# Bias-strip loading spread over the projection and self-attention loops: per-group strip loads with a wait per head group

A Trainium2 kernel in raw Bass, reviewed for correctness before it was run.

## The reference

~~~python
import numpy as np
import jax
import jax.numpy as jnp
def _softmax(x, axis=-1):
    return jax.nn.softmax(x, axis=axis)
def _gelu(x):
    return jax.nn.gelu(x, approximate=True)
def _silu(x):
    return jax.nn.silu(x)
def _sigmoid(x):
    return jax.nn.sigmoid(x)
def _layernorm(x, axis=-1, eps=1e-05):
    m = jnp.mean(x, axis=axis, keepdims=True)
    v = jnp.var(x, axis=axis, keepdims=True)
    return (x - m) / jnp.sqrt(v + eps)
def _scatter_add(tgt, idx, src, axis=0):
    return tgt.at[idx].add(src)
def _segment_sum(src, seg, n):
    return jax.ops.segment_sum(src, seg, n)
kernel_name = 'mk_decoder_postln_d1_seqx_r4_3c7790'
def setup_inputs(seed: int=0):
    np.random.seed(seed)
    _w = jnp.asarray
    def _rec_inputs():
        import jax
        import jax.numpy as jnp
        _rk = jax.random.key(seed)
        x = 7.22e-05 + 1 * jax.random.normal(jax.random.fold_in(_rk, 1), (4, 1024, 256), jnp.float32)
        _lenS = 1024 - jax.random.randint(jax.random.fold_in(_rk, 7), (4,), 0, max(1, 1024 // 4) + 1, jnp.int32)
        _lenS2 = 77 - jax.random.randint(jax.random.fold_in(_rk, 8), (4,), 0, max(1, 77 // 4) + 1, jnp.int32)
        _ctx_768P = jax.random.normal(jax.random.fold_in(_rk, 11), (4, 16, 192), jnp.float32)
        _ctx_768c = jax.random.dirichlet(jax.random.fold_in(_rk, 511), 0.3 * jnp.ones((16,), jnp.float32), (4, 77))
        _ctx_768t = jnp.einsum('bsk,bkd->bsd', _ctx_768c, _ctx_768P)
        _ctx_768t = _ctx_768t * jax.lax.rsqrt(jnp.mean(jnp.square(_ctx_768t)) + 1e-12) * 0.953939
        ctx_768 = 2.09791e-05 + 1.00001 * (_ctx_768t + 0.3 * jax.random.normal(jax.random.fold_in(_rk, 611), (4, 77, 192), jnp.float32))
        _validS = jnp.arange(1024)[None, :] < _lenS[:, None]
        _validS2 = jnp.arange(77)[None, :] < _lenS2[:, None]
        _causal = jnp.tril(jnp.ones((1024, 1024), dtype=bool))
        mask_BxS_bk0 = jnp.logical_not(jnp.broadcast_to(_validS[:, :], (4, 1024)))
        return (x, ctx_768, mask_BxS_bk0)
    x, ctx_768, mask_BxS_bk0 = _rec_inputs()
    def _L0_attn_setup():
        import jax, jax.numpy as jnp
        import numpy as np
        DIM = 256
        HEADS = 16
        HEAD_DIM = DIM // HEADS
        NUM_FILTERS = 4
        NUM_TAPS = 101
        RES = 128
        def _fir_fft(c, sig):
            R = sig.shape[0]
            L = R + c.shape[0] - 1
            out = jnp.fft.ifft(jnp.fft.fft(sig, n=L) * jnp.fft.fft(c, n=L)).real
            return out[:R]
        key = jax.random.key(seed)
        ks = jax.random.split(key, 5)
        B, S = (2, 512)
        x = jax.random.normal(ks[0], (B, S, DIM), dtype=jnp.float32)
        Wqkv = jax.random.normal(ks[1], (3 * DIM, DIM), dtype=jnp.float32) * DIM ** (-0.5)
        Wout = jax.random.normal(ks[2], (DIM, DIM), dtype=jnp.float32) * DIM ** (-0.5)
        Wpos = jax.random.normal(ks[3], (HEADS, NUM_FILTERS), dtype=jnp.float32) * 0.5
        coeffs = jax.random.normal(ks[4], (NUM_FILTERS, NUM_TAPS), dtype=jnp.float32) * 0.05
        return {'x': x, 'Wqkv': Wqkv, 'Wout': Wout, 'Wpos': Wpos, 'coeffs': coeffs}
    _L0_attn_all = _L0_attn_setup()
    _L0_attn_in = {k: v for k, v in _L0_attn_all.items() if k in ('Wqkv', 'Wout', 'Wpos', 'coeffs')}
    del _L0_attn_all
    def _L0_xattn_setup():
        import jax, jax.numpy as jnp
        import numpy as np
        NUM_HEADS = 16
        key = jax.random.key(seed)
        k1, k2, k3, k4, k5 = jax.random.split(key, 5)
        B, N, C = (4, 512, 256)
        N2, Cy = (256, 192)
        x = jax.random.normal(k1, (B, N, C), dtype=jnp.float32)
        y = jax.random.normal(k2, (B, N2, Cy), dtype=jnp.float32)
        pad_mask = jax.random.randint(k3, (B, N), 0, 2).astype(jnp.bool_)
        Wq = jax.random.normal(k4, (C, C), dtype=jnp.float32) * C ** (-0.5)
        Wkv = jax.random.normal(k5, (2 * C, Cy), dtype=jnp.float32) * Cy ** (-0.5)
        return {'x': x, 'y': y, 'pad_mask': pad_mask, 'Wq': Wq, 'Wkv': Wkv}
    _L0_xattn_all = _L0_xattn_setup()
    _L0_xattn_in = {k: v for k, v in _L0_xattn_all.items() if k in ('Wq', 'Wkv')}
    del _L0_xattn_all
    def _L0_ffn_setup():
        import jax, jax.numpy as jnp
        import numpy as np
        DIM = 256
        HID = 512
        E = 8
        K = 2
        R = 16
        B_, S_ = (2, 256)
        def _lora_in(xf, W, b, A, B):
            base = jnp.einsum('td,ehd->teh', xf, W)
            low = jnp.einsum('ter,ehr->teh', jnp.einsum('td,erd->ter', xf, A), B)
            return base + low + b
        def _lora_out(g, W, b, A, B):
            base = jnp.einsum('teh,edh->ted', g, W)
            low = jnp.einsum('ter,edr->ted', jnp.einsum('teh,erh->ter', g, A), B)
            return base + low + b
        key = jax.random.key(seed)
        ks = jax.random.split(key, 14)
        n = lambda k, shape, scale: jax.random.normal(k, shape, jnp.float32) * scale
        inp = {'x': jax.random.normal(ks[0], (B_, S_, DIM), jnp.float32), 'Wg': n(ks[1], (E, DIM), DIM ** (-0.5)), 'W1': n(ks[2], (E, HID, DIM), DIM ** (-0.5)), 'b1': jnp.zeros((E, HID), jnp.float32), 'A1': n(ks[3], (E, R, DIM), DIM ** (-0.5)), 'B1': n(ks[4], (E, HID, R), 0.01), 'W2': n(ks[5], (E, DIM, HID), HID ** (-0.5)), 'b2': jnp.zeros((E, DIM), jnp.float32), 'A2': n(ks[6], (E, R, HID), HID ** (-0.5)), 'B2': n(ks[7], (E, DIM, R), 0.01), 'W3': n(ks[8], (E, HID, DIM), DIM ** (-0.5)), 'b3': jnp.zeros((E, HID), jnp.float32), 'A3': n(ks[9], (E, R, DIM), DIM ** (-0.5)), 'B3': n(ks[10], (E, HID, R), 0.01)}
        return inp
    _L0_ffn_all = _L0_ffn_setup()
    _L0_ffn_in = {k: v for k, v in _L0_ffn_all.items() if k in ('Wg', 'W1', 'b1', 'A1', 'B1', 'W2', 'b2', 'A2', 'B2', 'W3', 'b3', 'A3', 'B3')}
    del _L0_ffn_all
    return {'x': x, 'ctx_768': ctx_768, 'mask_BxS_bk0': mask_BxS_bk0, 'L0_attn_Wqkv': _L0_attn_in['Wqkv'], 'L0_attn_Wout': _L0_attn_in['Wout'], 'L0_attn_Wpos': _L0_attn_in['Wpos'], 'L0_attn_coeffs': _L0_attn_in['coeffs'], 'L0_xattn_Wq': _L0_xattn_in['Wq'], 'L0_xattn_Wkv': _L0_xattn_in['Wkv'], 'L0_ffn_Wg': _L0_ffn_in['Wg'], 'L0_ffn_W1': _L0_ffn_in['W1'], 'L0_ffn_b1': _L0_ffn_in['b1'], 'L0_ffn_A1': _L0_ffn_in['A1'], 'L0_ffn_B1': _L0_ffn_in['B1'], 'L0_ffn_W2': _L0_ffn_in['W2'], 'L0_ffn_b2': _L0_ffn_in['b2'], 'L0_ffn_A2': _L0_ffn_in['A2'], 'L0_ffn_B2': _L0_ffn_in['B2'], 'L0_ffn_W3': _L0_ffn_in['W3'], 'L0_ffn_b3': _L0_ffn_in['b3'], 'L0_ffn_A3': _L0_ffn_in['A3'], 'L0_ffn_B3': _L0_ffn_in['B3']}
def reference(x, ctx_768, mask_BxS_bk0, L0_attn_Wqkv, L0_attn_Wout, L0_attn_Wpos, L0_attn_coeffs, L0_xattn_Wq, L0_xattn_Wkv, L0_ffn_Wg, L0_ffn_W1, L0_ffn_b1, L0_ffn_A1, L0_ffn_B1, L0_ffn_W2, L0_ffn_b2, L0_ffn_A2, L0_ffn_B2, L0_ffn_W3, L0_ffn_b3, L0_ffn_A3, L0_ffn_B3):
    import jax
    import jax.numpy as jnp
    def _L0_attn_ref(x, Wqkv, Wout, Wpos, coeffs):
        import jax, jax.numpy as jnp
        import numpy as np
        DIM = 256
        HEADS = 16
        HEAD_DIM = DIM // HEADS
        NUM_FILTERS = 4
        NUM_TAPS = 101
        RES = 128
        def _fir_fft(c, sig):
            R = sig.shape[0]
            L = R + c.shape[0] - 1
            out = jnp.fft.ifft(jnp.fft.fft(sig, n=L) * jnp.fft.fft(c, n=L)).real
            return out[:R]
        B, S, D = x.shape
        scale = HEAD_DIM ** (-0.5)
        proto = jnp.linspace(0.0, 1.0, RES).astype(x.dtype)
        table = jax.vmap(_fir_fft, in_axes=(0, None))(coeffs, proto).T
        r = jnp.arange(S)
        rel = jnp.abs(r[None, :] - r[:, None]).astype(jnp.float32) / max(S - 1, 1)
        idx = jnp.clip(jnp.round(rel * (RES - 1)).astype(jnp.int32), 0, RES - 1)
        pos_feat = table[idx]
        pos_bias = jnp.einsum('ijf,hf->hij', pos_feat, Wpos)
        qkv = jnp.einsum('bsd,ed->bse', x, Wqkv)
        q, k, v = jnp.split(qkv, 3, axis=-1)
        q = q.reshape(B, S, HEADS, HEAD_DIM)
        k = k.reshape(B, S, HEADS, HEAD_DIM)
        v = v.reshape(B, S, HEADS, HEAD_DIM)
        logits = jnp.einsum('bihd,bjhd->bhij', q, k) * scale + pos_bias[None]
        attn = jax.nn.softmax(logits, axis=-1)
        out = jnp.einsum('bhij,bjhd->bihd', attn, v).reshape(B, S, D)
        return jnp.einsum('bsd,ed->bse', out, Wout)
    def _L0_xattn_ref(x, y, pad_mask, Wq, Wkv):
        import jax, jax.numpy as jnp
        import numpy as np
        NUM_HEADS = 16
        B, N, C = x.shape
        N2 = y.shape[1]
        H = NUM_HEADS
        d = C // H
        scale = d ** (-0.5)
        q = (x @ Wq.T).reshape(B, N, H, d).transpose(0, 2, 1, 3)
        kv = (y @ Wkv.T).reshape(B, N2, 2, H, d).transpose(2, 0, 3, 1, 4)
        k, v = (kv[0], kv[1])
        attn = jnp.einsum('bhnd,bhmd->bhnm', q * scale, k)
        attn = jnp.where(pad_mask[:, None, :, None], attn, jnp.float32(-1000000000.0))
        attn = jax.nn.softmax(attn, axis=-1)
        out = jnp.einsum('bhnm,bhmd->bhnd', attn, v)
        return out.transpose(0, 2, 1, 3).reshape(B, N, C)
    def _L0_ffn_ref(x, Wg, W1, b1, A1, B1, W2, b2, A2, B2, W3, b3, A3, B3):
        import jax, jax.numpy as jnp
        import numpy as np
        DIM = 256
        HID = 512
        E = 8
        K = 2
        R = 16
        B_, S_ = (2, 256)
        def _lora_in(xf, W, b, A, B):
            base = jnp.einsum('td,ehd->teh', xf, W)
            low = jnp.einsum('ter,ehr->teh', jnp.einsum('td,erd->ter', xf, A), B)
            return base + low + b
        def _lora_out(g, W, b, A, B):
            base = jnp.einsum('teh,edh->ted', g, W)
            low = jnp.einsum('ter,edr->ted', jnp.einsum('teh,erh->ter', g, A), B)
            return base + low + b
        orig_shape = x.shape
        xf = x.reshape(-1, x.shape[-1])
        scores = jax.nn.softmax(xf @ Wg.T, axis=-1)
        expert_weights, expert_indices = jax.lax.top_k(scores, K)
        expert_weights = expert_weights / expert_weights.sum(-1, keepdims=True)
        gates = (jax.nn.one_hot(expert_indices, E, dtype=xf.dtype) * expert_weights[..., None]).sum(axis=1)
        h1 = _lora_in(xf, W1, b1, A1, B1)
        h3 = _lora_in(xf, W3, b3, A3, B3)
        g = jax.nn.silu(h1) * h3
        y_e = _lora_out(g, W2, b2, A2, B2)
        y = jnp.einsum('te,ted->td', gates, y_e)
        return y.reshape(orig_shape)
    x = _layernorm(x + _L0_attn_ref(x, L0_attn_Wqkv, L0_attn_Wout, L0_attn_Wpos, L0_attn_coeffs), axis=-1)
    x = _layernorm(x + _L0_xattn_ref(x, ctx_768, mask_BxS_bk0, L0_xattn_Wq, L0_xattn_Wkv), axis=-1)
    x = _layernorm(x + _L0_ffn_ref(x, L0_ffn_Wg, L0_ffn_W1, L0_ffn_b1, L0_ffn_A1, L0_ffn_B1, L0_ffn_W2, L0_ffn_b2, L0_ffn_A2, L0_ffn_B2, L0_ffn_W3, L0_ffn_b3, L0_ffn_A3, L0_ffn_B3), axis=-1)
    return x
_drawn_inputs = setup_inputs
def setup_inputs(seed=0):
    import zlib
    import numpy as np
    out = dict(_drawn_inputs(seed))
    spreads = {'L0_ffn_b1': (0.0, 0.1), 'L0_ffn_b2': (0.0, 0.1), 'L0_ffn_b3': (0.0, 0.1)}
    factors = {'L0_attn_Wpos': 3.149,
     'L0_attn_coeffs': 5.171,
     'L0_ffn_A1': 3.327,
     'L0_ffn_B1': 3.323,
     'L0_ffn_A2': 3.468,
     'L0_ffn_B2': 3.466,
     'L0_ffn_A3': 3.519,
     'L0_ffn_B3': 3.449}
    for name, (base, spread) in spreads.items():
        noise = np.random.default_rng([zlib.crc32(name.encode()), seed]).standard_normal(out[name].shape)
        drawn = base * np.exp(spread * noise) if base else spread * noise
        out[name] = jnp.asarray(drawn.astype(out[name].dtype))
    for name, factor in factors.items():
        out[name] = (out[name] * factor).astype(out[name].dtype)
    return out
~~~

## The kernel before

This version passed the check below.

Parts that the change does not touch are left out, as marked.

~~~python
from contextlib import ExitStack
import numpy as np
import concourse.bass as bass
from concourse import mybir
F32 = mybir.dt.float32
BF16 = mybir.dt.bfloat16
I32 = mybir.dt.int32
U8 = mybir.dt.uint8
ALU = mybir.AluOpType
ACT = mybir.ActivationFunctionType
AXX = mybir.AxisListType.X
RMAX = bass.bass_isa.ReduceOp.max
P = 128
B, S, D = 4, 1024, 256
T = B * S
H, HD = 16, 16
KT = D // P
HG, HPG = 4, 4
SLOTS = 6
ROWS = SLOTS * HD
NORM_ROW = ROWS
CH = 512
NCH = T // CH
JT = S // P
IH = S // CH
STEPS = JT * IH
STRIP = S + (JT - 1) * P
RES, TAPS, NF = 128, 101, 4
Q_PARTS = (0, 0, 0, 1, 1, 2)
K_PARTS = (0, 1, 2, 0, 1, 0)
TINY = 1e-25
def position_tables(nc, io):
    with ExitStack() as ctx:
        def sb(name, shape, dt=F32):
            return ctx.enter_context(nc.sbuf_tensor("pt_" + name, shape, dt))
        def sem(name):
            return ctx.enter_context(nc.semaphore("pt_" + name))
# ... lines 38 to 45 left out
        ps_small = ctx.enter_context(nc.psum_tensor("pt_small", [P, 2, 512], F32))
        ps_line = ctx.enter_context(nc.psum_tensor("pt_ps_line", [H, 4, 512], F32))
# ... lines 48 to 60 left out
            pe.wait_ge(loaded, 64)
            nc.tensor.matmul(ps_small[:TAPS, 0, :H], coeffs[:, :], wpos[:, :], start=True, stop=True).then_inc(mm, 1)
            pe.wait_ge(copied, 1)
            nc.tensor.matmul(ps_small[:RES, 1, :H], ramp[:, :], combined[:, :], start=True, stop=True).then_inc(mm, 1)
            pe.wait_ge(copied, 2)
            for n in range(4):
                last = nc.tensor.matmul(ps_line[:, n, :], table[:, :], onehot[:, n * 512:(n + 1) * 512],
                                        start=True, stop=True)
            last.then_inc(mm, 1)
        @block.vector
        def _(dve):
            dve.wait_ge(mm, 1)
            nc.vector.tensor_copy(combined[:, :], ps_small[:TAPS, 0, :H]).then_inc(copied, 1)
            dve.wait_ge(mm, 2)
            nc.vector.tensor_copy(table[:, :], ps_small[:RES, 1, :H]).then_inc(copied, 1)
            dve.wait_ge(mm, 3)
            flat = ps_line[:, :, :].rearrange("h a b -> h (a b)")
            nc.vector.reduce_max(peak[:, :], flat[:, 0:2 * S - 1], AXX).then_inc(copied, 1)
            dve.wait_ge(copied, 3)
            nc.vector.tensor_scalar(line[:, :], flat, peak[:, 0:1], 4.0, ALU.subtract, ALU.mult).then_inc(copied, 1)
def skew(eng, io, hg):
    lines = bass.AP(io["line"].tensor, hg * HPG * 2 * S + P - 1, [[2 * S, HPG], [-1, P], [1, STRIP]])
    return eng.dma_start(io["strips"][:, hg * HPG:(hg + 1) * HPG, :].rearrange("p h c -> h p c"), lines)
def load_strips(eng, io, strips, hg):
    return eng.dma_start(strips[:, hg, :, :], io["strips"][:, hg * HPG:(hg + 1) * HPG, :])
def project_qkv(nc, io, strips):
    with ExitStack() as ctx:
        def sb(name, shape, dt=F32):
            return ctx.enter_context(nc.sbuf_tensor("qp_" + name, shape, dt))
        def sem(name):
            return ctx.enter_context(nc.semaphore("qp_" + name))
        x = [sb(f"x{i}", [P, KT, CH]) for i in range(2)]
        w = sb("w", [P, KT, 3 * D])
        members = sb("members", [P, 8], BF16)
        parts = [sb(f"parts{u}", [P, 3, CH], BF16) for u in range(4)]
        rest = [sb(f"rest{u}", [P, CH]) for u in range(4)]
        squares = [sb(f"squares{u}", [P, CH], BF16) for u in range(4)]
        norms = [sb(f"norms{u}", [8, CH], BF16) for u in range(2)]
        v_out = [sb(f"v_out{i}", [P, 2, H, 32]) for i in range(2)]
        k_peak = sb("k_peak", [P, NCH * 2])
        k_max = sb("k_max", [P, 4])
        ps_u = [ctx.enter_context(nc.psum_tensor(f"qp_ps{u}", [P, CH], F32)) for u in range(6)]
        ps_n = [ctx.enter_context(nc.psum_tensor(f"qp_norm{u}", [8, CH], F32)) for u in range(2)]
        x_loaded = [sem(f"x_loaded{i}") for i in range(2)]
        w_loaded, init_done = sem("w_loaded"), sem("init_done")
        qk_ready, v_ready, norm_ready = sem("qk_ready"), sem("v_ready"), sem("norm_ready")
        hi_done, sq_done, rest_done, mid_done, lo_done = (
            sem(n) for n in ("hi_done", "sq_done", "rest_done", "mid_done", "lo_done"))
        root_done, peak_done, v_copied = sem("root_done"), sem("peak_done"), sem("v_copied")
# ... lines 110 to 112 left out
        kmax_stored = sem("kmax_stored")
        skewed, strips_loaded = sem("skewed"), sem("strips_loaded")
        per_unit = [16 * (SLOTS + 1), 16 * (SLOTS + 1), 16 * SLOTS, 16 * SLOTS]
        block = ctx.enter_context(nc.Block())
        xT = io["xT"].rearrange("(k p) t -> p k t", p=P)
        @block.sync
        def _(sp):
# ... lines 120 to 123 left out
            def store(c, i):
                for u in range(4):
                    dst = (io["qstack"] if u < 2 else io["kstack"])[u % 2]
                    which = Q_PARTS if u < 2 else K_PARTS
                    for part, ready in ((0, hi_done), (1, mid_done), (2, lo_done)):
                        sp.wait_ge(ready, 4 * c + u + 1)
                        for slot in range(SLOTS):
                            if which[slot] == part:
                                sp.dma_start(dst[slot * P:(slot + 1) * P, bass.ts(c, CH)],
                                             parts[u][:, part, :]).then_inc(unit_stored[u], 16)
                    if u < 2:
                        sp.wait_ge(root_done, 2 * c + u + 1)
                        sp.dma_start(dst[NORM_ROW * 8:NORM_ROW * 8 + 8, bass.ts(c, CH)],
                                     norms[u][:, :]).then_inc(unit_stored[u], 16)
                for n in range(2):
                    sp.wait_ge(v_copied, 2 * c + n + 1)
                    rows = io["vpad"][bass.ds(c * CH + n * 2 * P, 2 * P), :]
                    sp.dma_start(rows.rearrange("(t p) e -> p t e", p=P),
                                 v_out[n][:, :, :, :].rearrange("p t h e -> p t (h e)")).then_inc(v_stored[n], 16)
            with sp.Fori(0, NCH // 2 - 1) as pair:
                for i in range(2):
                    c0 = 2 * pair
                    store(c0 + i, i)
                    sp.dma_start(x[i][:, :, :], xT[:, :, bass.ts(c0 + i + 2, CH)]).then_inc(x_loaded[i], 16)
            for i in range(2):
                store(NCH - 2 + i, i)
            sp.wait_ge(kmax_steps, 5)
            sp.dma_start(io["kmax"], k_max[:, 3:4]).then_inc(kmax_stored, 16)
            sp.wait_ge(kmax_stored, 16)
            for u in range(4):
                sp.wait_ge(unit_stored[u], per_unit[u] * NCH)
            for n in range(2):
                sp.wait_ge(v_stored[n], 16 * NCH)
        @block.tensor
        def _(pe):
            pe.wait_ge(w_loaded, 32)
            def norm(c, u):
# ... lines 161 to 165 left out
                nc.tensor.matmul(ps_n[u % 2][:, :], members[:, :], squares[u][:, :],
                                 start=True, stop=True).then_inc(norm_ready, 1)
            with pe.Fori(0, NCH // 2) as pair:
                for i in range(2):
                    c = 2 * pair + i
# ... lines 171 to 191 left out
        def _(act):
            def finish(c, u):
                act.wait_ge(rest_done, 4 * c + u + 1)
                nc.scalar.activation(parts[u][:, 1, :], rest[u][:, :], ACT.Copy).then_inc(mid_done, 1)
                if u < 2:
                    act.wait_ge(norm_ready, 4 * c + u + 1)
                    nc.scalar.activation(norms[u][:, :], ps_n[u % 2][:, :], ACT.Sqrt).then_inc(root_done, 1)
            with act.Fori(0, NCH, 1) as c:
                for u in range(4):
                    act.wait_ge(qk_ready, 4 * c + u + 1)
# ... lines 202 to 210 left out
        def _(dve):
            nc.vector.memset(k_max[:, :], 0.0).then_inc(kmax_steps, 1)
            for n in range(2):
                nc.vector.memset(v_out[n][:, :, :, HD:32], 1.0).then_inc(init_done, 1)
            with dve.Fori(0, NCH, 1) as c:
                for u in range(4):
                    dve.wait_ge(sq_done, 4 * c + u + 1)
                    nc.vector.tensor_tensor(rest[u][:, :], ps_u[u][:, :], parts[u][:, 0, :],
                                            ALU.subtract).then_inc(rest_done, 1)
                for n in range(2):
                    dve.wait_ge(v_ready, 2 * c + n + 1)
                    dve.wait_ge(v_stored[n], 16 * c)
                    nc.vector.tensor_copy(v_out[n][:, :, :, 0:HD],
                                          ps_u[4 + n][:, :].rearrange("p (t h e) -> p t h e", t=2, h=H)
                                          ).then_inc(v_copied, 1)
                for u in range(2):
                    dve.wait_ge(norm_ready, 4 * c + 2 + u + 1)
                    nc.vector.reduce_max(k_peak[0:8, bass.ds(2 * c + u, 1)], ps_n[u][:, :], AXX).then_inc(peak_done, 1)
            dve.wait_ge(peak_done, 2 * NCH)
            nc.vector.reduce_max(k_max[0:8, 0:1], k_peak[0:8, :], AXX).then_inc(kmax_steps, 1)
            dve.wait_ge(kmax_steps, 4)
            nc.vector.tensor_scalar(k_max[:, 3:4], k_max[:, 2:3], -1.05, None, ALU.mult).then_inc(kmax_steps, 1)
        @block.gpsimd
        def _(pool):
            skew(pool, io, 0).then_inc(skewed, 16)
            with pool.Fori(0, NCH, 1) as c:
                for u in range(4):
                    pool.wait_ge(mid_done, 4 * c + u + 1)
                    nc.gpsimd.tensor_tensor(parts[u][:, 2, :], rest[u][:, :], parts[u][:, 1, :],
                                            ALU.subtract).then_inc(lo_done, 1)
            pool.wait_ge(skewed, 16)
            load_strips(pool, io, strips, 0).then_inc(strips_loaded, 16)
            pool.wait_ge(kmax_steps, 2)
            nc.gpsimd.partition_all_reduce(k_max[:, 1:2], k_max[:, 0:1], P, RMAX).then_inc(kmax_steps, 1)
            pool.wait_ge(strips_loaded, 16)
def self_attention(nc, io, strips):
    with ExitStack() as ctx:
        def sb(name, shape, dt=F32):
            return ctx.enter_context(nc.sbuf_tensor("sa_" + name, shape, dt))
        def sem(name):
            return ctx.enter_context(nc.semaphore("sa_" + name))
        RING = 4
        q = [sb(f"q{i}", [ROWS + 1, HPG, S], BF16) for i in range(2)]
        k = [sb(f"k{i}", [ROWS + 1, HPG, S], BF16) for i in range(2)]
        v = [sb(f"v{i}", [P, JT, P]) for i in range(2)]
        probs = [sb(f"probs{i}", [P, HPG, CH]) for i in range(RING)]
        o_out = [sb(f"o_out{i}", [P, CH]) for i in range(2)]
        k_max = sb("k_max", [P, 1])
        ones = sb("ones", [P, S], BF16)
        zeros = sb("zeros", [P, 4 * D])
        ps_s = [ctx.enter_context(nc.psum_tensor(f"sa_s{i}", [P, 2, CH], F32)) for i in range(2)]
        ps_o = [ctx.enter_context(nc.psum_tensor(f"sa_o{i}", [P, CH], F32)) for i in range(2)]
        skewed, strips_loaded, ones_set = sem("skewed"), sem("strips_loaded"), sem("ones_set")
        zeros_set, table_cleared = sem("zeros_set"), sem("table_cleared")
        kmax_loaded = sem("kmax_loaded")
        shift_set = sem("shift_set")
        loaded = [sem(f"loaded{i}") for i in range(2)]
        scores_ready, added, exp_done, pv_done = (sem(n) for n in ("scores_ready", "added", "exp_done", "pv_done"))
        o_copied = sem("o_copied")
        o_stored = [sem(f"o_stored{i}") for i in range(2)]
        NS = B * STEPS
        block = ctx.enter_context(nc.Block())
        vsrc = io["vpad"].rearrange("(b j p) (g c) -> b g p j c", j=JT, p=P, c=P)
        def rows_of(stack, hg, b, n):
            return bass.AP(stack.tensor, (hg // 2) * ((ROWS + 1) * 8 * T) + (hg % 2) * (4 * T) + b * S,
                           [[8 * T, n], [T, HPG], [1, S]])
        @block.sync
        def _(sp):
            def load(hg, b):
                i = b % 2
                sp.dma_start(q[i][:, :, :], rows_of(io["qstack"], hg, b, ROWS + 1)).then_inc(loaded[i], 16)
                sp.dma_start(k[i][0:ROWS, :, :], rows_of(io["kstack"], hg, b, ROWS)).then_inc(loaded[i], 16)
                sp.dma_start(v[i][:, :, :], vsrc[b, hg]).then_inc(loaded[i], 16)
            sp.dma_start(k_max[:, :], io["kmax"]).then_inc(kmax_loaded, 16)
            load(0, 0)
            load(0, 1)
            for hg in range(1, HG):
                skew(sp, io, hg).then_inc(skewed, 16)
            sp.wait_ge(skewed, 16 * (HG - 1))
            for hg in range(1, HG):
                load_strips(sp, io, strips, hg).then_inc(strips_loaded, 16)
            with sp.Fori(0, HG - 1) as hg:
                for b in (2, 3):
                    sp.wait_ge(pv_done, hg * NS + STEPS * (b - 1))
                    load(hg, b)
                for b in (0, 1):
                    sp.wait_ge(pv_done, hg * NS + STEPS * (b + 3))
                    load(hg + 1, b)
            for b in (2, 3):
                sp.wait_ge(pv_done, (HG - 1) * NS + STEPS * (b - 1))
                load(HG - 1, b)
        @block.tensor
        def _(pe):
            pe.wait_ge(shift_set, 2 * HPG)
            def scores(hg, t):
                b, ih, jt = t // STEPS, (t // JT) % IH, t % JT
                if t % STEPS == 0:
                    pe.wait_ge(loaded[b % 2], 48 * (2 * hg + b // 2) + 48)
                for half in range(2):
                    if t > 0:
                        pe.wait_ge(added, 2 * (hg * NS + t) + half - 1)
                    for n in range(2):
                        h = 2 * half + n
                        last = nc.tensor.matmul(ps_s[half][:, n, :], k[b % 2][:, h, jt * P:(jt + 1) * P],
                                                q[b % 2][:, h, ih * CH:(ih + 1) * CH], start=True, stop=True)
                    last.then_inc(scores_ready, 1)
            def values(hg, t):
                b, ih, jt = t // STEPS, (t // JT) % IH, t % JT
                if jt == 0:
                    pe.wait_ge(o_copied, hg * 2 * B + max(2 * b + ih - 1, 0))
                pe.wait_ge(exp_done, hg * NS + t + 1)
                for h in range(HPG):
                    last = nc.tensor.matmul(ps_o[ih][32 * h:32 * h + 32, :], v[b % 2][:, jt, 32 * h:32 * h + 32],
                                            probs[t % RING][:, h, :], start=(jt == 0), stop=(jt == JT - 1))
                last.then_inc(pv_done, 1)
            LAG = 2
            with pe.Fori(0, HG) as hg:
                for t in range(NS + LAG):
                    if t < NS:
                        scores(hg, t)
                    if t >= LAG:
                        values(hg, t - LAG)
        @block.vector
        def _(dve):
            nc.vector.memset(ones[ROWS:ROWS + 1, :], 1.0).then_inc(ones_set, 1)
            dve.wait_ge(kmax_loaded, 16)
            dve.wait_ge(ones_set, 1)
            for i in range(2):
                for h in range(HPG):
                    nc.vector.tensor_scalar(k[i][ROWS:ROWS + 1, h, :], ones[ROWS:ROWS + 1, :],
                                            k_max[ROWS:ROWS + 1, 0:1], None, ALU.mult).then_inc(shift_set, 1)
            with dve.Fori(0, HG) as hg:
                for t in range(NS):
                    ih, jt = (t // JT) % IH, t % JT
                    c0 = ih * CH + (JT - 1 - jt) * P
                    if t >= RING:
                        dve.wait_ge(pv_done, hg * NS + t - RING + 1)
                    else:
                        dve.wait_ge(pv_done, hg * NS)
                    for half in range(2):
                        dve.wait_ge(scores_ready, 2 * (hg * NS + t) + half + 1)
                        nc.vector.tensor_tensor(probs[t % RING][:, 2 * half:2 * half + 2, :], ps_s[half][:, :, :],
                                                strips[:, hg, 2 * half:2 * half + 2, c0:c0 + CH],
                                                ALU.add).then_inc(added, 1)
                dve.wait_ge(strips_loaded, 16 * (HG - 1))
        @block.scalar
        def _(act):
            def copy_out(hg, n):
                act.wait_ge(pv_done, hg * NS + JT * (n + 1))
                act.wait_ge(o_stored[n % 2], 16 * (hg * B + n // 2))
                nc.scalar.activation(o_out[n % 2][:, :], ps_o[n % 2][:, :], ACT.Copy).then_inc(o_copied, 1)
            with act.Fori(0, HG) as hg:
                for t in range(NS):
                    act.wait_ge(added, 2 * (hg * NS + t) + 2)
                    nc.scalar.activation(probs[t % RING][:, :, :], probs[t % RING][:, :, :], ACT.Exp,
                                         scale=0.25).then_inc(exp_done, 1)
                    if t % JT == 3 and t > JT:
# ... lines 368 to 370 left out
        def _(pool):
# ... lines 372 to 374 left out
            for n in range(NT // 4):
                pool.dma_start(table[:, n * 4 * D:(n + 1) * 4 * D], zeros[:, :]).then_inc(table_cleared, 16)
            with pool.Fori(0, HG) as hg:
                for n in range(2 * B):
                    pool.wait_ge(o_copied, hg * 2 * B + n + 1)
                    pool.dma_start(io["oT"][hg, :, n * CH:(n + 1) * CH], o_out[n % 2][:, :]).then_inc(o_stored[n % 2], 16)
            for i in range(2):
                pool.wait_ge(o_stored[i], 16 * HG * B)
            pool.wait_ge(table_cleared, 16 * (NT // 4))
def check_and_exact_attention(nc, io, strips):
    with ExitStack() as ctx:
        def sb(name, shape, dt=F32):
            return ctx.enter_context(nc.sbuf_tensor("ex_" + name, shape, dt))
        def sem(name):
            return ctx.enter_context(nc.semaphore("ex_" + name))
# ... lines 390 to 393 left out
        oT_heads = io["oT"].rearrange("g (h r) t -> (g h) r t", r=32)
        def load_dens(eng, done):
            for n in range(NCH):
                eng.dma_start(den[n * H:(n + 1) * H, :], oT_heads[:, HD, n * CH:(n + 1) * CH]).then_inc(done, 16)
        def store_recs(eng, done):
            for n in range(NCH):
                eng.dma_start(io["rec"][:, n * CH:(n + 1) * CH], rec[n * H:(n + 1) * H, :]).then_inc(done, 16)
        with ExitStack() as inner:
            def sem_a(name):
                return inner.enter_context(nc.semaphore("ck_" + name))
# ... lines 404 to 407 left out
            def _(sp):
                load_dens(sp, den_loaded)
                sp.wait_ge(rec_done, 1)
                store_recs(sp, rec_stored)
                sp.wait_ge(rec_stored, 16 * NCH)
            @block.vector
            def _(dve):
                dve.wait_ge(den_loaded, 16 * NCH)
                nc.vector.tensor_reduce(low[:, 0:1], den[:, :], AXX, ALU.min).then_inc(steps, 1)
                dve.wait_ge(steps, 1)
# ... lines 418 to 427 left out
        SPLIT = 3
        q = sb("q", [ROWS + SPLIT, HPG, S], BF16)
        k = sb("k", [ROWS + SPLIT, HPG, S], BF16)
        v = sb("v", [P, JT, P])
        work = sb("work", [P, HPG, CH])
        o_out = sb("o_out", [P, CH])
        ident = sb("ident", [P, P])
        peaks = sb("peaks", [P, HPG * JT])
        shift = sb("shift", [HPG * JT, 2, P])
        shift_parts = sb("shift_parts", [HPG * JT, SPLIT, P], BF16)
        ps_s = [ctx.enter_context(nc.psum_tensor(f"ex_s{i}", [P, 2, CH], F32)) for i in range(2)]
        ps_o = [ctx.enter_context(nc.psum_tensor(f"ex_o{i}", [P, CH], F32)) for i in range(2)]
        ps_t = ctx.enter_context(nc.psum_tensor("ex_t", [HPG * JT, P], F32))
# ... lines 441 to 447 left out
        NM = HPG * JT
        block = ctx.enter_context(nc.Block())
        def rows_of(stack, hg, b):
            return bass.AP(stack.tensor, (hg // 2) * ((ROWS + 1) * 8 * T) + (hg % 2) * (4 * T) + b * S,
                           [[8 * T, ROWS], [T, HPG], [1, S]])
        @block.sync
        def _(sp):
            needed = sp.value_load(flag[0:1, 0:1], min_val=0, max_val=1)
            with sp.If(needed > 0):
                sp.dma_start(ident[:, :], io["ident"]).then_inc(ident_loaded, 16)
                with sp.Fori(0, HG) as hg:
                    with sp.Fori(0, B) as b:
                        g = hg * B + b
                        sp.wait_ge(pv_done, g * STEPS)
# ... lines 462 to 469 left out
                        for ih in range(IH):
                            sp.wait_ge(o_copied, IH * g + ih + 1)
                            sp.dma_start(io["oT"][hg, :, bass.ds(b * S + ih * CH, CH)], o_out[:, :]).then_inc(o_stored, 16)
                sp.wait_ge(o_stored, 16 * IH * HG * B)
                load_dens(sp, den_loaded)
                sp.wait_ge(rec_done, 1)
                store_recs(sp, rec_stored)
                sp.wait_ge(rec_stored, 16 * NCH)
        @block.tensor
        def _(pe):
            needed = pe.value_load(flag[0:1, 0:1], min_val=0, max_val=1)
            with pe.If(needed > 0):
                pe.wait_ge(ident_loaded, 16)
                pe.wait_ge(ones_set, 1)
                with pe.Fori(0, HG * B) as g:
                    pe.wait_ge(loaded, 48 * g + 48)
                    for n in range(NM):
# ... lines 487 to 497 left out
                    for t in range(STEPS):
                        ih, jt = t // JT, t % JT
                        pe.wait_ge(pv_done, STEPS * g + t)
                        for h in range(HPG):
                            last = nc.tensor.matmul(ps_s[h // 2][:, h % 2, :], k[:, h, jt * P:(jt + 1) * P],
                                                    q[:, h, ih * CH:(ih + 1) * CH], start=True, stop=True)
# ... lines 504 to 506 left out
                        if jt == 0:
                            pe.wait_ge(o_copied, IH * g + ih)
                        for h in range(HPG):
                            last = nc.tensor.matmul(ps_o[ih][32 * h:32 * h + 32, :], v[:, jt, 32 * h:32 * h + 32],
                                                    work[:, h, :], start=(jt == 0), stop=(jt == JT - 1))
                        last.then_inc(pv_done, 1)
        @block.vector
        def _(dve):
            needed = dve.value_load(flag[0:1, 0:1], min_val=0, max_val=1)
            with dve.If(needed > 0):
                nc.vector.memset(k[ROWS:ROWS + SPLIT, :, :], 1.0).then_inc(ones_set, 1)
                with dve.Fori(0, HG) as hg:
                    with dve.Fori(0, B) as b:
                        g = hg * B + b
                        for n in range(NM):
# ... lines 522 to 524 left out
                            nc.vector.tensor_tensor(work[:, 0:2, :].rearrange("p a c -> p (a c)"),
                                                    ps_s[0][:, :, :].rearrange("p a c -> p (a c)"),
                                                    strips[:, hg, h, c0:c0 + S], ALU.add).then_inc(logits_added, 1)
                            dve.wait_ge(logits_added, NM * g + n + 1)
                            nc.vector.reduce_max(peaks[:, n:n + 1], work[:, 0:2, :].rearrange("p a c -> p (a c)"),
# ... lines 530 to 544 left out
                        for t in range(STEPS):
                            ih, jt = t // JT, t % JT
                            c0 = ih * CH + (JT - 1 - jt) * P
                            for half in range(2):
                                dve.wait_ge(scores_ready, 2 * (STEPS * g + t) + half + 1)
                                nc.vector.tensor_tensor(work[:, 2 * half:2 * half + 2, :], ps_s[half][:, :, :],
                                                        strips[:, hg, 2 * half:2 * half + 2, c0:c0 + CH],
                                                        ALU.add).then_inc(added, 1)
                dve.wait_ge(den_loaded, 16 * NCH)
                nc.vector.reciprocal(rec[:, :], den[:, :]).then_inc(rec_done, 1)
        @block.scalar
        def _(act):
            needed = act.value_load(flag[0:1, 0:1], min_val=0, max_val=1)
            with act.If(needed > 0):
                with act.Fori(0, HG * B) as g:
                    for t in range(STEPS):
                        act.wait_ge(added, 2 * (STEPS * g + t) + 2)
# ... lines 562 to 567 left out
NK, CD = 77, 192
NKB = HPG * NK
TT = CH // P
NTT = T // P
E_, HID, R = 8, 512, 16
EPS = 1e-5
# ... lines 574 to 595 left out
def cross_block(nc, io, x2_all, logits):
    with ExitStack() as ctx:
        def sb(name, shape, dt=F32):
            return ctx.enter_context(nc.sbuf_tensor("cb_" + name, shape, dt))
        def sem(name):
            return ctx.enter_context(nc.semaphore("cb_" + name))
# ... lines 602 to 627 left out
        pT = sb("pT", [NK, H, CH])
        oT = sb("oT", [P, HG, CH])
        dinv = sb("dinv", [P, TT, H])
        stats = [sb(f"stats{i}", [P, TT, 6]) for i in range(2)]
        moments = [sb(f"moments{i}", [P, TT, 4]) for i in range(2)]
        rstd = [sb(f"rstd{i}", [P, TT]) for i in range(2)]
        ps_l = [ctx.enter_context(nc.psum_tensor(f"cb_l{i}", [P, 2, 512], F32)) for i in range(2)]
        ps = [ctx.enter_context(nc.psum_tensor(f"cb_ps{i}", [P, 512], F32)) for i in range(4)]
# ... lines 636 to 640 left out
        for c in range(2):
            keys += [("pT", c, t, n) for t in range(TT) for n in range(4)]
            keys += [("o", c, g) for g in range(HG)]
            keys += [("o_tok", c, t) for t in range(TT)]
        for c in range(2):
# ... lines 646 to 650 left out
        l_drained = [sem(f"l_drained{i}") for i in range(2)]
        def wait_drained(eng, it, key):
            eng.wait_ge(drained[banks.bank[key]], banks.after(it, key))
        def wait_filled(eng, it, key):
            eng.wait_ge(filled[banks.bank[key]], banks.after(it, key))
        def drain(instruction, key):
            instruction.then_inc(drained[banks.bank[key]], 1)
# ... lines 658 to 663 left out
        SET_UP = 1 + KT + 3 + B * (1 + KT)
# ... lines 665 to 674 left out
        def _(sp):
            def load(b, c):
                tok = (2 * b + c) * CH
                for k in range(KT):
                    sp.dma_start(oc[c][:, k, :], bass.AP(io["oT"].tensor, tok + k * 2 * P * T,
                                                         [[32 * T, 8], [T, HD], [1, CH]])).then_inc(o_loaded[c], 16)
                    sp.dma_start(recb[c][:, k, :], bass.AP(io["rec"].tensor, tok + k * 8 * T,
                                                           [[T, 8], [0, HD], [1, CH]])).then_inc(o_loaded[c], 16)
            def load_x(b, c):
                sp.dma_start(x1[c][:, :, :], io["x"][bass.ds((2 * b + c) * CH, CH), :].rearrange(
                    "(t p) d -> p t d", p=P)).then_inc(x_loaded[c], 16)
            for dst, name in ((ctx_a, "ctxT_a"), (ctx_b, "ctxT_b"), (wkv_a, "wkvT_a"), (wkv_b, "wkvT_b"),
# ... lines 687 to 690 left out
            for c in range(2):
                load(0, c)
                load_x(0, c)
            with sp.Fori(0, B - 1) as b:
                for c in range(2):
                    wait_filled(sp, b, ("proj", c, 1))
# ... lines 697 to 701 left out
        def _(pe):
# ... lines 703 to 712 left out
            pe.wait_ge(set_up, SET_UP)
            with pe.Fori(0, B) as b:
                def open_bank(key):
                    pe.wait_ge(drained[banks.bank[key]], banks.before(b, key))
# ... lines 717 to 765 left out
                for i, (c, t) in enumerate(tiles):
# ... lines 767 to 769 left out
                    if t == TT - 1:
                        pe.wait_ge(v_placed, b + 1)
                        for n in range(4):
                            wait_drained(pe, b, ("pT", c, TT - 1, n))
                        for g in range(HG):
                            open_bank(("o", c, g))
                            for h in range(HPG):
                                last = nc.tensor.matmul(bank(("o", c, g))[32 * h:32 * h + 32, :],
                                                        v_now[:, (4 * g + h) * 32:(4 * g + h + 1) * 32],
                                                        pT[:, 4 * g + h, :], start=True, stop=True)
                            fill(last, ("o", c, g))
                        for g in range(HG):
                            wait_drained(pe, b, ("o", c, g))
                        for s in range(TT):
                            open_bank(("o_tok", c, s))
                            for g in range(HG):
                                last = nc.tensor.transpose(bank(("o_tok", c, s))[:, g * P:(g + 1) * P],
                                                           oT[:, g, s * P:(s + 1) * P], ident[:, :])
# ... lines 788 to 807 left out
        def _(act):
            with act.Fori(0, B) as b:
                def copy(key, out, scale=1.0, rows=P):
                    wait_filled(act, b, key)
# ... lines 812 to 918 left out
        def _(pool):
            pool.wait_ge(set_up, SET_UP)
            with pool.Fori(0, B) as b:
# ... lines 922 to 930 left out
                for c in range(2):
                    roots(c, var_done, rstd_done)
                    nc.gpsimd.tensor_copy(mask_now[c][:, :], mask[:, bass.ds((2 * b + c) * TT, TT)]).then_inc(mask_placed, 1)
                    pool.wait_ge(mask_placed, 2 * b + c + 1)
                    for t in range(TT):
# ... lines 936 to 945 left out
NT = T * 2 // P + E_
FAC = 3 * D + 3 * HID
U32 = mybir.dt.uint32
def route_and_merge(nc, io, x2_all, logits, weights, rows, tile_expert, w1, w3, w2):
    with ExitStack() as ctx:
        def sb(name, shape, dt=F32):
            return ctx.enter_context(nc.sbuf_tensor("ro_" + name, shape, dt))
        def sem(name):
            return ctx.enter_context(nc.semaphore("ro_" + name))
# ... lines 955 to 967 left out
        ps_c = [ctx.enter_context(nc.psum_tensor(f"ro_c{i}", [P, NTT, E_], F32)) for i in range(2)]
        ps_m = [ctx.enter_context(nc.psum_tensor(f"ro_m{i}", [P, HID], F32)) for i in range(6)]
# ... lines 970 to 1089 left out
def experts(nc, io, tile_expert, w1, w3, w2):
    with ExitStack() as ctx:
        def sb(name, shape, dt=F32):
            return ctx.enter_context(nc.sbuf_tensor("xp_" + name, shape, dt))
        def sem(name):
            return ctx.enter_context(nc.semaphore("xp_" + name))
        KH = HID // P
# ... lines 1097 to 1105 left out
        ps_h = [ctx.enter_context(nc.psum_tensor(f"xp_ps_h{i}", [P, 2, HID], F32)) for i in range(2)]
        ps_x = ctx.enter_context(nc.psum_tensor("xp_ps_x", [P, KT, P], F32))
        ps_g = ctx.enter_context(nc.psum_tensor("xp_ps_g", [P, KH, P], F32))
        ps_y = ctx.enter_context(nc.psum_tensor("xp_ps_y", [P, 512], F32))
# ... lines 1110 to 1116 left out
        LOOPED = NT - 4
        def pipeline(eng, head, body, tail):
            head()
            with eng.Fori(0, LOOPED // 2) as pair:
# ... lines 1121 to 1124 left out
        def _(sp):
            sp.dma_start(ident[:, :], io["ident"]).then_inc(const_loaded, 16)
            def load(s, parity):
                sp.dma_start(x[parity % 2][:, :], io["table_x"][bass.ds(s * P, P), :]).then_inc(x_loaded[parity % 2], 16)
            load(0, 0)
            load(1, 1)
            sp.dma_start(b13[:, :, :, :].rearrange("p e a h -> p (e a h)"),
                         bass.AP(io["b13"].tensor, 0, [[0, P], [1, E_ * 2 * HID]])).then_inc(const_loaded, 16)
            sp.dma_start(b2[:, :, :].rearrange("p e d -> p (e d)"),
                         bass.AP(io["b2"].tensor, 0, [[0, P], [1, E_ * D]])).then_inc(const_loaded, 16)
            def store(s, parity):
                sp.wait_ge(y_done, s + 1)
                sp.dma_start(io["table_y"][bass.ds(s * P, P), :], y[parity % 2][:, :]).then_inc(y_stored[parity % 2], 16)
            def next_x(s, parity):
                sp.wait_ge(x_turned, s - 1)
# ... lines 1140 to 1266 left out
def combine(nc, io, x2_all, weights, rows):
    with ExitStack() as ctx:
        def sb(name, shape, dt=F32):
            return ctx.enter_context(nc.sbuf_tensor("co_" + name, shape, dt))
        def sem(name):
            return ctx.enter_context(nc.semaphore("co_" + name))
# ... lines 1273 to 1341 left out
        def _(sp):
# ... lines 1343 to 1348 left out
            for i in range(2):
                sp.wait_ge(stored[i], 16 * NCH // 2)
def decoder_layer(nc, io):
    def scratch(name, shape, dt=F32):
        io[name] = nc.dram_tensor(name, shape, dt).ap()
# ... lines 1354 to 1365 left out
    with nc.sbuf_tensor("bias_strips", [P, HG, HPG, STRIP], F32) as strips:
# ... lines 1367 to 1369 left out
    with ExitStack() as ctx:
        def sb(name, shape, dt=F32):
            return ctx.enter_context(nc.sbuf_tensor(name, shape, dt))
# ... lines 1373 to 1378 left out
        with ExitStack() as inner:
            w1 = inner.enter_context(nc.sbuf_tensor("w1", [P, E_, KT, HID], F32))
            w3 = inner.enter_context(nc.sbuf_tensor("w3", [P, E_, KT, HID], F32))
            w2 = inner.enter_context(nc.sbuf_tensor("w2", [P, E_, HID // P, D], F32))
# ... lines 1383 to 1385 left out
def constants():
# ... lines 1387 to 1393 left out
    return {
# ... lines 1395 to 1401 left out
        "order": np.tile(np.arange(E_, 0, -1, dtype=np.float32), (P, 1)),
# ... lines 1403 to 1425 left out
def kernel(**inputs):
# ... lines 1427 to 1430 left out
    for name, a in {**laid_out(**{k: np.asarray(v) for k, v in inputs.items()}), **constants()}.items():
        arrays[name] = np.ascontiguousarray(a)
        io[name] = nc.dram_tensor(name, a.shape, mybir.dt.from_np(a.dtype), kind="ExternalInput").ap()
    io["out"] = nc.dram_tensor("out", (B, S, D), F32, kind="ExternalOutput").ap()
# ... lines 1435 to 1437 left out
~~~

## The change

The bias strips take nearly 4 MB of DMA per head group, and the three later groups used to be fetched in one burst at the start of self-attention, ahead of the query, key and value loads of SP's loop. This version fetches the strips of group `hg + 1` while group `hg` is being computed, after the loads of its last two batches, and the Vector engine waits at the top of each group until its strips are there. In the projection, the GpSimd loop is cut in two so that group 0's strips are loaded halfway instead of after the last chunk. `load_strips` takes a `bass.ds` slice so that it accepts a loop register.

~~~diff
--- before.py
+++ after.py
@@ -81,9 +81,9 @@
 def skew(eng, io, hg):
     lines = bass.AP(io["line"].tensor, hg * HPG * 2 * S + P - 1, [[2 * S, HPG], [-1, P], [1, STRIP]])
     return eng.dma_start(io["strips"][:, hg * HPG:(hg + 1) * HPG, :].rearrange("p h c -> h p c"), lines)
 def load_strips(eng, io, strips, hg):
-    return eng.dma_start(strips[:, hg, :, :], io["strips"][:, hg * HPG:(hg + 1) * HPG, :])
+    return eng.dma_start(strips[:, hg, :, :], io["strips"][:, bass.ds(hg * HPG, HPG), :])
 def project_qkv(nc, io, strips):
     with ExitStack() as ctx:
         def sb(name, shape, dt=F32):
             return ctx.enter_context(nc.sbuf_tensor("qp_" + name, shape, dt))
@@ -232,15 +232,19 @@
             nc.vector.tensor_scalar(k_max[:, 3:4], k_max[:, 2:3], -1.05, None, ALU.mult).then_inc(kmax_steps, 1)
         @block.gpsimd
         def _(pool):
             skew(pool, io, 0).then_inc(skewed, 16)
-            with pool.Fori(0, NCH, 1) as c:
+            def low_parts(c):
                 for u in range(4):
                     pool.wait_ge(mid_done, 4 * c + u + 1)
                     nc.gpsimd.tensor_tensor(parts[u][:, 2, :], rest[u][:, :], parts[u][:, 1, :],
                                             ALU.subtract).then_inc(lo_done, 1)
+            with pool.Fori(0, NCH // 2) as c:
+                low_parts(c)
             pool.wait_ge(skewed, 16)
             load_strips(pool, io, strips, 0).then_inc(strips_loaded, 16)
+            with pool.Fori(0, NCH // 2) as c:
+                low_parts(c + NCH // 2)
             pool.wait_ge(kmax_steps, 2)
             nc.gpsimd.partition_all_reduce(k_max[:, 1:2], k_max[:, 0:1], P, RMAX).then_inc(kmax_steps, 1)
             pool.wait_ge(strips_loaded, 16)
 def self_attention(nc, io, strips):
@@ -285,15 +289,14 @@
             load(0, 0)
             load(0, 1)
             for hg in range(1, HG):
                 skew(sp, io, hg).then_inc(skewed, 16)
-            sp.wait_ge(skewed, 16 * (HG - 1))
-            for hg in range(1, HG):
-                load_strips(sp, io, strips, hg).then_inc(strips_loaded, 16)
             with sp.Fori(0, HG - 1) as hg:
                 for b in (2, 3):
                     sp.wait_ge(pv_done, hg * NS + STEPS * (b - 1))
                     load(hg, b)
+                sp.wait_ge(skewed, 16 * (HG - 1))
+                load_strips(sp, io, strips, hg + 1).then_inc(strips_loaded, 16)
                 for b in (0, 1):
                     sp.wait_ge(pv_done, hg * NS + STEPS * (b + 3))
                     load(hg + 1, b)
             for b in (2, 3):
@@ -339,8 +342,9 @@
                 for h in range(HPG):
                     nc.vector.tensor_scalar(k[i][ROWS:ROWS + 1, h, :], ones[ROWS:ROWS + 1, :],
                                             k_max[ROWS:ROWS + 1, 0:1], None, ALU.mult).then_inc(shift_set, 1)
             with dve.Fori(0, HG) as hg:
+                dve.wait_ge(strips_loaded, 16 * hg)
                 for t in range(NS):
                     ih, jt = (t // JT) % IH, t % JT
                     c0 = ih * CH + (JT - 1 - jt) * P
                     if t >= RING:
~~~

## The check

The check is the build for the chip, then a run in the instruction-level simulator with its race detector on. The run must end, and the outputs must be finite and agree with the reference within bounds. The ways it can end:

A. it passes
B. a data race: two accesses to the same memory (SBUF, PSUM or DRAM) that nothing orders, a PSUM bank conflict among them
C. a semaphore race: a wait that different increments can meet, or an increment or clear that is not ordered with a wait and can change what the wait sees
D. deadlock or hang: instructions wait on each other for ever, whether the build finds the cycle, the simulator stops, or the run times out
E. NaN or inf turns up in an output or on the way
F. wrong values: finite, but they differ from the reference by more than the check allows
G. a read of memory that was never written or still holds another tile's data, or an access out of bounds
H. the build refuses the kernel: no space, an operand or instruction that the hardware rules do not allow, or a check of the builder such as low-precision accumulation
I. the chip stops the program with an error

## The review, before the run

**Strips of groups 1 to 3 in SBUF.** The writer is SP, `load_strips(sp, io, strips, hg + 1)`. The reader is the Vector engine's add on `strips[:, hg, ...]`. The order comes from `dve.wait_ge(strips_loaded, 16 * hg)` at the top of each trip. With `sp.Fori(0, HG - 1)`, SP runs hg = 0, 1, 2 and loads groups 1, 2, 3, one increment of 16 each. The waits are 0, 16, 32 and 48, so each asks for exactly the loads up to its own group. The kept wait for 48 after the loop also matches, and it covers the later reads in `check_and_exact_attention`.

**Can another load satisfy a wait early?** All three loads share one semaphore and the waits for 16 and 32 ask for only part of the total, so two in flight would be a fault. NS = 64 and STEPS = 16. The load of group 2 sits in SP's trip hg = 1, behind `pv_done` >= 64 + 32 = 96. Reaching 96 needs group 1 adds, which follow the Vector engine's wait for 16. The load of group 1 has therefore landed before that of group 2 starts. The same holds for group 3 behind 160. No two loads overlap.

**Write against earlier reads.** The DMA into group hg + 1 runs while the Vector engine reads group hg. The slices are disjoint: the largest c0 is 512 + 896 = 1408, and 1408 + 512 = 1920 = STRIP. Each slice of groups 1 to 3 is written once in self-attention.

**Deadlock.** SP in trip hg needs `pv_done` of hg·64 + 16, + 32, + 48 and + 64. All are reachable from group hg alone, whose strips came in the trip before, or in the projection for group 0. The load of group hg + 1 is issued after the + 32 wait, before any group hg + 1 work needs it. The in-loop wait for `skewed` >= 48 depends only on three DMAs issued before the loop, and repeating it in later trips is harmless. The tensor and scalar engines gain no new wait.

**Strips in DRAM.** Groups 1 to 3 are written by `skew(sp, io, hg)`. They are read only after `sp.wait_ge(skewed, 16 * (HG - 1))`, which needs all three increments. The loads `load(0, 2)` and `load(0, 3)` now precede that wait, but they read the stacks and `vpad`, not the strips.

**q, k, v reuse.** The `pv_done` thresholds and `loaded` counts are unchanged. Only the DMA order on SP's queue moved, and nothing needs the old order.

**Projection, GpSimd.** NCH = 8. The first loop covers c = 0..3 and the second `low_parts(c + NCH // 2)` covers 4..7. The `mid_done` waits still run 1..32, and `lo_done` still reaches 32. The middle `pool.wait_ge(skewed, 16)` waits on a DMA issued at the start, so it can only delay. The DMA fills `strips`, allocated outside this function, and GpSimd waits for it before the block ends. The `kmax_steps` sequence is untouched.

**Indexing and build.** `bass.ds` with a plain integer already occurs in `store` for the last two chunks. Indexing by `hg + 1` already occurs through `vsrc[b, hg]` in `load(hg + 1, b)`. Bounds: (hg + 1)·4 + 4 <= 16 heads, and slice index at most 3. A wait whose register value is 0 exists already in `dve.wait_ge(pv_done, hg * NS)`. Sizes agree: 4 × 1920 fp32 per partition on both sides.

**Least trusted place.** The DMA in `load_strips` now has a register offset on both sides, and its SBUF destination `strips[:, hg, :, :]` is dynamic. The other DMAs visible here have a register offset only on the DRAM side. The partition dimension stays static in dim 0 and the offset moves along the free dimension, as the Vector engine's own dynamic read of `strips` does. It should be accepted.

Numerics are unchanged: the same bytes reach the same places.

A 86%, B 4%, C 2%, D 2%, E 0.5%, F 1%, G 1%, H 3%, I 0.5%

Forecast: A.

## The result

The version deadlocked.

~~~text
DeadlockException: Deadlock detected!
simulate(): machine quiescent with 14 timeline(s) still parked — deadlock:
  core 0 I-3044: parked on SemWait { wait: SyncWait { sync_type: semaphore, id: 130, ant_name: Some("sa_strips_loaded"), wait_mode: sem_ge_imm, wait_value: Some(48), wait_reg: None }, receive_overhead_ns: 11 }
  core 0 I-3060: parked on SemWait { wait: SyncWait { sync_type: semaphore, id: 139, ant_name: Some("sa_added"), wait_mode: sem_ge_reg, wait_value: None, wait_reg: Some("Activation_tmp_3057") }, receive_overhead_ns: 8 }
  core 0 I-8633: parked on SemWait { wait: SyncWait { sync_type: semaphore, id: 141, ant_name: Some("sa_pv_done"), wait_mode: sem_ge_reg, wait_value: None, wait_reg: Some("SP_tmp_812") }, receive_overhead_ns: 0 }
  core 0 I-8644: parked on DeviceAcquire { device: Engine { engine: PE, component: WAIT_STAGE }, role: OTHER, parts: DeviceParts { mask: 65535, mode: 0 } }
  core 0 I-8797: parked on DeviceAcquire { device: Engine { engine: Activation, component: WAIT_STAGE }, role: OTHER, parts: DeviceParts { mask: 65535, mode: 0 } }
  core 0 I-8865: parked on SemWait { wait: SyncWait { sync_type: semaphore, id: 142, ant_name: Some("sa_o_copied"), wait_mode: sem_ge_reg, wait_value: None, wait_reg: Some("Pool_tmp_3640") }, receive_overhead_ns: 8 }
  core 0 I-942: parked on DeviceAcquire { device: Engine { engine: PE, component: WAIT_STAGE }, role: OTHER, parts: DeviceParts { mask: 65535, mode: 0 } }
  core 0 I-942: parked on SemWait { wait: SyncWait { sync_type: semaphore, id: 139, ant_name: Some("sa_added"), wait_mode: sem_ge_reg, wait_value: None, wait_reg: Some("PE_tmp_939") }, receive_overhead_ns: 29 }
  core 0 I-943: parked on DeviceAcquire { device: Engine { engine: PE, component: WAIT_STAGE }, role: OTHER, parts: DeviceParts { mask: 65535, mode: 0 } }
  core 0 I-945: parked on DeviceAcquire { device: Engine { engine: PE, component: WAIT_STAGE }, role: OTHER, parts: DeviceParts { mask: 65535, mode: 0 } }
  core 0 I-946: parked on DeviceAcquire { device: Engine { engine: PE, component: WAIT_STAGE }, role: OTHER, parts: DeviceParts { mask: 65535, mode: 0 } }
  Core 0: PE waits for DVE, DVE waits for SP, SP waits for PE.
  The program has branches, so an instruction said to be still to come may never run.
  Core 0: PE is stuck at I-942 (Matmult, kernel.py:317): sa_added (Sem139) is 128 and must be >= 129. DVE I-2075 (TensorTensor, kernel.py:356) adds 1 on each pass of its loop, and DVE is stuck in that loop at I-3044; 127 more instructions would add to it.
[cut]
~~~

## The repair

A later version passed the same check. Against the failing version:

~~~diff
--- before.py
+++ after.py
@@ -350,19 +350,18 @@
                     if t >= RING:
                         dve.wait_ge(pv_done, hg * NS + t - RING + 1)
                     else:
                         dve.wait_ge(pv_done, hg * NS)
                     for half in range(2):
                         dve.wait_ge(scores_ready, 2 * (hg * NS + t) + half + 1)
                         nc.vector.tensor_tensor(probs[t % RING][:, 2 * half:2 * half + 2, :], ps_s[half][:, :, :],
                                                 strips[:, hg, 2 * half:2 * half + 2, c0:c0 + CH],
                                                 ALU.add).then_inc(added, 1)
-                dve.wait_ge(strips_loaded, 16 * (HG - 1))
         @block.scalar
         def _(act):
             def copy_out(hg, n):
                 act.wait_ge(pv_done, hg * NS + JT * (n + 1))
                 act.wait_ge(o_stored[n % 2], 16 * (hg * B + n // 2))
                 nc.scalar.activation(o_out[n % 2][:, :], ps_o[n % 2][:, :], ACT.Copy).then_inc(o_copied, 1)
             with act.Fori(0, HG) as hg:
                 for t in range(NS):
                     act.wait_ge(added, 2 * (hg * NS + t) + 2)
~~~

## Why

**The fault.** The wait `dve.wait_ge(strips_loaded, 16 * (HG - 1))` stands at the indentation of `for t in range(NS):`, so it is the last statement inside `with dve.Fori(0, HG) as hg:`. It runs at the end of every trip and asks for 48 each time.

Before the change this did no harm. SP issued all three strip loads ahead of its own loop, with no `pv_done` wait in front of them, so 48 arrived whatever the Vector engine was doing. In the new version the loads of groups 2 and 3 depend on progress that the Vector engine can make only after it passes this wait.

**Code order.**
- Vector engine, trip 0: the wait for `16 * hg` = 0, then 64 × 2 = 128 adds, then the wait for 48, and only then trip 1.
- SP, trip 0: `pv_done` >= 16 and 32, load of group 1's strips, `pv_done` >= 48 and 64. Trip 1: `pv_done` >= 80, then 96, then load of group 2's strips. Group 3's load comes in trip 2.
- PE, group 1: `scores` at t = 0 waits for no add. At t = 1, half 0, it needs `added` >= 2·(64 + 1) + 0 − 1 = 129. `values` starts only at t = `LAG` = 2.

**How it stops.** Group 0 finishes: `added` is 128 and `pv_done` is 64. By the code, `strips_loaded` can then be at most 16.

The Vector engine holds at 48. PE needs its 129th add, the first add of Vector trip 1. SP needs `pv_done` 80, which PE gives only from group 1. The scalar engine needs `added` >= 130.

This matches "PE waits for DVE, DVE waits for SP, SP waits for PE" and "sa_added (Sem139) is 128 and must be >= 129".

The message also tells the two `strips_loaded` waits apart. I-3044 has `wait_value: Some(48)` and `wait_reg: None`, so it is the old constant wait. The new wait depends on the loop variable.

**The repair.** It removes that one line and touches nothing else, so it alone is the cure. Nothing is silenced. The wait at the top of each trip still asks for 0, 16, 32 and 48, exactly the loads up to that trip's group. Its last value, 48, also covers what the removed line ensured at the end: all three loads have landed before the Vector engine leaves its loop.

Moving the line out one level, after the loop, should also end the deadlock (not run). It would only repeat the top wait of trip 3.

**What had no part.** The `bass.ds` slice in `load_strips`, the register offset on both sides of that DMA, the in-loop `skewed` wait and the split GpSimd loop all remain in the version that passed.

**Not settled.** The message as shown prints neither the value of `strips_loaded` nor the contents of SP's wait register. The 16 and the 80 come from counting. Part of the tool's text is cut.

## On a chip

It would hang on a chip too: the three engines wait in a ring for semaphore increments that none of them can issue. This rests on the code's own counts and on the Trainium skill's page "Debugging Trainium Hangs", which lists an unsatisfiable set of semaphore waits as a cause of kernel hangs; no chip run is shown.

## The review in hindsight

The step that went wrong is "The kept wait for 48 after the loop also matches, and it covers the later reads in `check_and_exact_attention`." The review took the wait to stand after the `Fori` without checking its indentation. In the printed kernel the line is level with `for t in range(NS):`, one step deeper than `with dve.Fori(0, HG) as hg:`, so it belongs to the loop body and runs four times.

The deadlock paragraph then inherited the mistake. It found SP's `pv_done` thresholds "reachable from group hg alone", which is right for SP's trip hg. It never walked the Vector engine's step from one trip to the next, where the 48 stands.

The section on early satisfaction already held the needed fact: the load of group 2 sits behind `pv_done` >= 96, which needs group 1 adds. Set beside a wait for 48 at the end of trip 0, that closes the ring.

The least trust went to the register-offset DMA, which the passing version keeps. Deadlock was given 2%.

## What to carry to other kernels

When loads issued up front are moved into a loop, list every existing wait on their semaphore and read its indentation to see how often it runs. A wait for the final total inside a loop body closes no such ring while no producer depends on progress that comes after that wait. It becomes a ring as soon as a later producer needs progress from a later trip. For each wait, count what the producer can have issued each time the wait is reached, trip 0 included, not only at the end of the program.
